# A change to a kernel

A Trainium2 kernel in Tile for eight cores. Each change is traced through the code before it is run; then its result is given, and at the end why.

## The inputs

From the reference program:

~~~python
kernel_name = 'mk_adaln_d1_jaxref_r8_395dfc'
_drawn_inputs = setup_float32
def setup_float32(seed: int=0):
    np.random.seed(seed)
    _w = jnp.asarray
    def _L0_attn_setup():
        import jax, jax.numpy as jnp
        import numpy as np
        HEADS = 16
        KV_HEADS = 4
        DIM_HEAD = 64
        SCALE = DIM_HEAD ** (-0.5)
        def _rotate_half(x):
            x1, x2 = jnp.split(x, 2, axis=-1)
            return jnp.concatenate((-x2, x1), axis=-1)
        def _rope_freqs(n, d):
            inv_freq = 1.0 / 10000.0 ** (jnp.arange(0, d, 2, dtype=jnp.float32) / d)
            freqs = jnp.einsum('i,j->ij', jnp.arange(n, dtype=jnp.float32), inv_freq)
            return jnp.concatenate((freqs, freqs), axis=-1)
        key = jax.random.key(0)
        ks = jax.random.split(key, 4)
        b, n, dim = (2, 256, 128)
        inner = HEADS * DIM_HEAD
        s = dim ** (-0.5)
        return {'x': jax.random.normal(ks[0], (b, n, dim), jnp.float32), 'Wq': jax.random.normal(ks[1], (dim, inner), jnp.float32) * s, 'Wkv': jax.random.normal(ks[2], (dim, DIM_HEAD * KV_HEADS * 2), jnp.float32) * s, 'Wo': jax.random.normal(ks[3], (inner, dim), jnp.float32) * s, 'bo': jnp.zeros((dim,), jnp.float32)}
    _L0_attn_in = _L0_attn_setup()
    def _L0_ffn_setup():
        import jax, jax.numpy as jnp
        import numpy as np
        def _binarize(w):
            alpha = jax.lax.stop_gradient(jnp.mean(jnp.abs(w), axis=1, keepdims=True))
            bw = alpha * jnp.sign(w)
            return w + jax.lax.stop_gradient(bw - w)
        key = jax.random.key(0)
        k1, k2, k3, k4, k5 = jax.random.split(key, 5)
        D, H = (128, 512)
        x = jax.random.normal(k1, (64, 196, D), dtype=jnp.float32)
        w1 = jax.random.normal(k2, (H, D), dtype=jnp.float32) * 0.02
        b1 = jax.random.normal(k3, (H,), dtype=jnp.float32) * 0.02
        w2 = jax.random.normal(k4, (D, H), dtype=jnp.float32) * 0.02
        b2 = jax.random.normal(k5, (D,), dtype=jnp.float32) * 0.02
        return {'x': x, 'w1': w1, 'b1': b1, 'w2': w2, 'b2': b2}
    _L0_ffn_in = _L0_ffn_setup()
    _L0_c = _w((lambda *s: np.random.randn(*s).astype(np.float32) * 0.05)(16, 128))
    _L0_wmod = _w((lambda *s: np.random.randn(*s).astype(np.float32) * 0.05)(128, 6 * 128) * 128 ** (-0.5))
    _d = {'L0_attn_x': _L0_attn_in['x'], 'L0_attn_Wq': _L0_attn_in['Wq'], 'L0_attn_Wkv': _L0_attn_in['Wkv'], 'L0_attn_Wo': _L0_attn_in['Wo'], 'L0_attn_bo': _L0_attn_in['bo'], 'L0_ffn_w1': _L0_ffn_in['w1'], 'L0_ffn_b1': _L0_ffn_in['b1'], 'L0_ffn_w2': _L0_ffn_in['w2'], 'L0_ffn_b2': _L0_ffn_in['b2'], 'L0_c': _L0_c, 'L0_wmod': _L0_wmod}
    _x0 = _d['L0_attn_x']
    _d['L0_attn_x'] = jax.random.normal(jax.random.fold_in(jax.random.key(0), 1), (16, 256, 128), dtype=_x0.dtype)
    del _x0
    return _d
def setup_float32(seed=0):
    import zlib
    import numpy as np
    out = dict(_drawn_inputs(seed))
    spreads = {'L0_attn_bo': (0.0, 0.325)}
    factors = {'L0_ffn_w1': 6.708, 'L0_ffn_b1': 8.0, 'L0_ffn_w2': 6.502, 'L0_ffn_b2': 8.0}
    for name, (base, spread) in spreads.items():
        noise = np.random.default_rng([zlib.crc32(name.encode()), seed]).standard_normal(out[name].shape)
        drawn = base * np.exp(spread * noise) if base else spread * noise
        out[name] = jnp.asarray(drawn.astype(out[name].dtype))
    for name, factor in factors.items():
        out[name] = (out[name] * factor).astype(out[name].dtype)
    return out
def setup_inputs():
    return {k: jnp.asarray(v).astype(jnp.bfloat16) for k, v in setup_float32(0).items()}
~~~

## The kernel

This version passes the check below. Lines that stand in the diff are not repeated here, as marked.

~~~python
import numpy as np
import ml_dtypes
import concourse.bass as bass
import concourse.tile as tile
from concourse import mybir
from concourse.libnrt import (
    PhysicalAddress,
    get_dma_mask_from_physical,
    logical_to_physical_core_id,
)
AF = mybir.ActivationFunctionType
OP = mybir.AluOpType
BF = mybir.dt.bfloat16
F32 = mybir.dt.float32
AX = mybir.AxisListType
# ... lines 16 to 22 stand in the diff
def _consts():
    ident = np.eye(128, dtype=np.float32)
    fold = np.zeros((128, 128), np.float32)
    for m in range(128):
        d = m if m < 64 else (m - 64 + 32) % 64
        fold[d, m] = 1.0
        fold[64 + (d + 32) % 64, m] = 1.0
    freq = 1.0 / 10000.0 ** (np.arange(0, 64, 2, dtype=np.float32) / 64)
    pos = np.array([2 * p + c for c in range(2) for p in range(128)], np.float32)
    ang = np.concatenate([freq, freq])[:, None] * pos[None, :]
    sign = np.where(np.arange(64) < 32, 1.0, -1.0)[:, None]
    table = np.concatenate([np.cos(ang), sign * np.sin(ang)], 0)
    return np.concatenate([ident, fold, table], 1).astype(ml_dtypes.bfloat16)
def kernel(tc, ins, outs):
    nc = tc.nc
    x, cin = ins["L0_attn_x"], ins["L0_c"]
    wq, wkv, wo = ins["L0_attn_Wq"], ins["L0_attn_Wkv"], ins["L0_attn_Wo"]
    w1, w2 = ins["L0_ffn_w1"], ins["L0_ffn_w2"]
    out = outs[0]
    cdram = nc.inline_tensor(_consts(), name="adaln_consts")
# ... lines 43 to 50 stand in the diff
        def T(shape, dt, name):
            return cst.tile(shape, dt, name=name)
        xb = [T([128, 2, 128], BF, f"x{b}") for b in range(2)]
        con = T([128, 512], BF, "con")
        cT = T([128, 2], BF, "cT")
        wmods = T([128, 768], BF, "wmods")
        wqs = [T([128, 4, 2, 64], BF, f"wqs{g}") for g in range(4)]
        wks = T([128, 4, 2, 64], BF, "wks")
        wvs = T([128, 256], BF, "wvs")
        wos = T([128, 8, 128], BF, "wos")
# ... lines 61 to 67 stand in the diff
        rope2 = rope.unsqueeze(1).to_broadcast([128, 2, 256])
        def load_wq(eng, g, d):
# ... lines 70 to 100 stand in the diff
        ca1 = T([128, 2], F32, "ca1")
        cb1 = T([128, 2], F32, "cb1")
        xn = [T([128, 2, 128], BF, f"xn{b}") for b in range(2)]
        hT = [T([128, 256], BF, f"hT{b}") for b in range(2)]
        kk = [T([128, 4, 256], BF, f"kk{b}") for b in range(2)]
        va = [T([128, 2, 4, 65], BF, f"va{b}") for b in range(2)]
        gcl = T([128, 2, 2], F32, "gcl")
        gt = T([128, 2, 2], F32, "gt")
        bg = T([128, 2, 2], F32, "bg")
        dg = T([128, 2, 3, 128], BF, "dg")
        gabc = T([128, 2, 128], BF, "gabc")
        wog = [T([128, 8, 128], BF, f"wog{b}") for b in range(2)]
        al = T([128, 5], F32, "al")
        ag = T([128, 2], F32, "ag")
        sg1 = T([128, 4, 128], BF, "sg1")
        sg2 = T([128, 512], BF, "sg2")
        w1T = T([128, 512], BF, "w1T")
        w2T = [T([128, 4, 128], BF, f"w2T{b}") for b in range(2)]
        qs = [T([128, 8, 2, 256], BF, f"qs{b}") for b in range(2)]
        ob = [T([128, 2, 1024], BF, f"ob{b}") for b in range(2)]
        oT = [T([128, 8, 256], BF, f"oT{b}") for b in range(2)]
# ... lines 122 to 182 stand in the diff
            for i, j in ((0, 2), (1, 5)):
# ... lines 184 to 292 stand in the diff
                    sp = ps_s.tile([128, 2, 256], F32, name="sx", tag="s")
                    for h in range(2):
                        nc.tensor.matmul(out=sp[:, h, :], lhsT=qs[b][:, i, h, qc * 128:(qc + 1) * 128], rhs=kk[b][:, i // 2, :], start=True, stop=True)
                    mx = wrk.tile([128, 2], F32, name="mx", tag="mx")
                    nc.vector.tensor_reduce(out=mx[:], in_=sp[:], axis=AX.X, op=OP.max)
                    nc.vector.tensor_scalar_mul(out=mx[:], in0=mx[:], scalar1=-0.125)
                    pq = wrk.tile([128, 2, 256], BF, name="pq", tag="pq")
                    for h in range(2):
                        nc.scalar.activation(out=pq[:, h, :], in_=sp[:, h, :], func=AF.Exp, scale=0.125, bias=mx[:, h:h + 1])
                    tp = ps_t.tile([128, 2, 2, 128], BF, name="tx", tag="t")
                    for h in range(2):
                        for kc in range(2):
                            nc.tensor.transpose(out=tp[:, h, kc, :], in_=pq[:, h, kc * 128:(kc + 1) * 128], identity=ident)
                    pt = wrk.tile([128, 2, 2, 128], BF, name="pt", tag="pt")
                    nc.vector.tensor_copy(out=pt[:], in_=tp[:])
                    op = ps_o.tile([128, 2, 65], F32, name="ox", tag="o")
                    for h in range(2):
                        for kc in range(2):
                            nc.tensor.matmul(out=op[:, h, :], lhsT=pt[:, h, kc, :], rhs=va[b][:, kc, i // 2, :], start=kc == 0, stop=kc == 1)
                    rc = wrk.tile([128, 2], F32, name="rx", tag="rx")
                    nc.vector.reciprocal(out=rc[:], in_=op[:, :, 64])
# ... lines 314 to 375 stand in the diff
            masks = {}
            arms = []
            for arm in tc.SwitchCoreId([mybir.EngineType.Pool, mybir.EngineType.SP], n=128):
                r = arm.logical % 8
                base = arm.logical - r
                src = int(arm) % 128
                dst = logical_to_physical_core_id(base, arm.node_id_4)
                if r == 0:
                    tot = 0
                    for q in range(1, 8):
                        s = logical_to_physical_core_id(base + q, arm.node_id_4)
                        tot += bin(get_dma_mask_from_physical(s, dst)).count("1")
                    cc.wait_entry_barrier(synchronizes=[land[:]])
                    cc.wait_inc(recv, tot, acquire=[land[:]])
                    ov = out.rearrange("(r b) (p c) d -> r b p (c d)", b=2, c=2)
                    for b in range(2):
                        nc.sync.dma_start(out=ov[0, b], in_=fin[:, b, :])
                    for q in range(1, 8):
                        nc.sync.dma_start(out=ov[q].rearrange("b p f -> p b f"), in_=land[:, q, :].rearrange("p (b f) -> p b f", b=2))
                else:
                    pa = PhysicalAddress.from_phys(dst, node_id=arm.node_id_4)
                    cc.remote_dma(land[:, r, :], fin[:].rearrange("p b f -> p (b f)"), remote_sem=recv, pid=pa.pnc, routing_id=pa.rid,
                                  dma_engine_mask=get_dma_mask_from_physical(src, dst))
~~~

## The check

Each version is built for the chip and then run in the instruction-level simulator with its race detector on. The run must end, and the outputs must be finite and agree with the reference within bounds. A version can fail by a data race, a semaphore race, a deadlock, NaN or inf, wrong values, a read of memory that it has not written, or a refusal by the build. The simulator fills memory that was never written with NaN and refuses most reads of bytes that still belong to an earlier tile. Tile gives a tile its slot at its first write; tiles of one tag take their slots in the order in which the code first writes them, while other ready work may be reordered; a deadlock over slots is found when the kernel is built.

## Change 1, to the kernel above

~~~diff
--- before.py
+++ after.py
@@ -16,7 +16,28 @@
 EPS = 1e-5
 LO, HI = 1e-20, 1e20
 ET = mybir.EngineType
+ORDER = """
+stat0:V mex:A rs0:A msl:V xn0:V mm:P mcp:V tx0:P gate:G ht0:V stat1:V u0_0:P q1:P u0_23:P ur0_0:V sg1:A r1:V
+dga:G u0_1:P cb1:G rs1:A gap:P ur0_1:V q0:P sg2:A ur0_23:V q5:P gabc:A r0:V kp0_0:P tw1:P kc0_0:A ab2:V cw1:A
+s0_1:P q6:P r5:V e0_1:A vp0:P s1_1:P wog1:G r6:V vc0:A q2:P s1_0:P e1_1:A r2:V q3:P kp0_1:P e1_0:A s0_0:P r3:V
+q4:P e0_0:A p1:P r4:V q7:P wog0:G kc0_1:A rc1:V s3_1:P nm1:V s2_1:P e3_1:A p0:P xn1:V kp0_23:P e2_1:A rc0:V
+s2_0:P nm0:V tx1:P kc0_23:A ag:G s3_0:P ht1:V w2a0:G e2_0:A r7:V u1_23:P w2a1:G e3_0:A q14:P ur1_23:V s4_0:P
+bgd:G q15:P e4_0:A s7_1:P r14:V q10:P e7_1:A t0_1:P r15:V s5_0:P oc0_1:A u1_01:P r10:V s4_1:P e5_0:A q8:P
+ur1_01:V p2:P e4_1:A s6_0:P q9:P rc2:V r8:V e6_0:A kp1_01:P s5_1:P r9:V p4:P e5_1:A q13:P s7_0:P nm2:V
+kc1_01:A q12:P r13:V p5:P e7_0:A s9_1:P r12:V q11:P e9_1:A s8_1:P r11:V vp1:P e8_1:A kp1_23:P s8_0:P rc5:V
+vc1:A rc4:V wb1:P nm4:V s11_1:P e8_0:A tw21:P nm5:V p3:P e11_1:A cw21:V s11_0:P rc3:V t4_5:P nm3:V e11_0:A
+p8:P oc4_5:V s9_0:P p11:P rc8:V e9_0:A nm8:V s10_1:P wb0:P ab1:V wo0_1:P e10_1:A p9:P rc11:V s10_0:P kc1_23:A
+al:G nm11:V s6_1:P e10_0:A rc9:V t2_3:P nm9:V p7:P e6_1:A oc2_3:V s14_0:P p10:P rc7:V e14_0:A nm7:V s15_1:P
+t8_9:P rc10:V e15_1:A nm10:V s12_0:P p6:P oc8_9:V e12_0:A s13_0:P rc6:V t10_11:P nm6:V e13_0:A s14_1:P
+oc10_11:V wo2_3:P e14_1:A s13_1:P t6_7:P e13_1:A p14:P oc6_7:V s12_1:P rc14:V p13:P nm14:V e12_1:A s15_0:P
+rc13:V t14:P e15_0:A nm13:V p12:P wo4_5:P oc14:A rc12:V wo6_7:P tbl:A nm12:V p15:P x10:V t12_13:P rc15:V
+wo8_9:P st20:V wo10_11:P oc12_13:A nm15:V pw0:G t15:P wo12_13:P oc15:A wo14:P h20:V wo15:P t20:P x11:V hh0:V
+st21:V hp0_1:P hp0_0:P gl0_2:A ck:V tw20:P pw1:G gl0_3:A cw20:V gl0_0:A h21:V gl0_1:A t21:P fb0:P f0_0:P hh1:V
+f0_1:P f0_2:P f0_3:P hp1_0:P fin0:V bp:P hp1_1:P gl1_0:A bs:V gl1_2:A fb1:P f1_0:P gl1_1:A gl1_3:A f1_1:P
+f1_2:P f1_3:P fin1:V
+""".split()
 GUARD_ENGINES = [ET.PE, ET.Activation, ET.DVE, ET.Pool]
+COMPUTE = {ET.PE, ET.Activation, ET.DVE, ET.Pool}
 def input_shard_spec():
     mesh = ("core_a", "core_b", "hbm")
     return {"L0_attn_x": (mesh, None, None), "L0_c": (mesh, None)}
@@ -43,8 +64,8 @@
     with (
         tc.sbuf_pool(name="cst", bufs=1) as cst,
         tc.sbuf_pool(name="wrk", bufs=2) as wrk,
-        tc.psum_pool(name="ps_s", bufs=3) as ps_s,
-        tc.psum_pool(name="ps_m", bufs=2) as ps_m,
+        tc.psum_pool(name="ps_s", bufs=2) as ps_s,
+        tc.psum_pool(name="ps_m", bufs=3) as ps_m,
         tc.psum_pool(name="ps_o", bufs=2) as ps_o,
         tc.psum_pool(name="ps_t", bufs=1) as ps_t,
     ):
@@ -61,7 +82,7 @@
         w1s = T([128, 4, 128], BF, "w1s")
         w2s = T([128, 512], BF, "w2s")
         vec = T([128, 6], BF, "vec")
-        ones = T([128, 128], BF, "ones")
+        ones = T([128, 512], BF, "ones")
         epst = T([128, 1], F32, "epst")
         mhalf = T([128, 2], F32, "mhalf")
         ident, fold, rope = con[:, 0:128], con[:, 128:256], con[:, 256:512]
@@ -70,31 +91,28 @@
             eng.dma_start(out=wqs[g][:, :, d, :], in_=wq[:, g * 256:(g + 1) * 256].rearrange("k (h e) -> k h e", h=4))
         def load_wk(eng, d):
             eng.dma_start(out=wks[:, :, d, :], in_=wkv[:, 0:256].rearrange("k (h e) -> k h e", h=4))
+        nc.scalar.preload_act_table_set("natural_log_exp_and_others")
         nc.sync.dma_start(out=xb[0][:], in_=x[0].rearrange("(p c) d -> p c d", c=2))
-        nc.scalar.dma_start(out=cT[:], in_=cin.rearrange("b d -> d b"), allow_slow_non_contiguous=True)
-        nc.gpsimd.dma_start(out=wmods[:], in_=ins["L0_wmod"][:, :])
-        nc.sync.dma_start(out=con[:], in_=cdram[:, :])
-        load_wk(nc.scalar, 0)
-        load_wk(nc.sync, 1)
-        load_wq(nc.gpsimd, 0, 0)
-        load_wq(nc.sync, 0, 1)
-        nc.scalar.preload_act_table_set("natural_log_exp_and_others")
+        nc.scalar.dma_start(out=wmods[:], in_=ins["L0_wmod"][:, :])
+        nc.sync.dma_start(out=cT[:], in_=cin.rearrange("b d -> d b"), allow_slow_non_contiguous=True)
+        nc.scalar.dma_start(out=con[:], in_=cdram[:, :])
+        load_wk(nc.sync, 0)
+        load_wk(nc.scalar, 1)
+        load_wq(nc.sync, 0, 0)
+        load_wq(nc.scalar, 0, 1)
         nc.sync.dma_start(out=wvs[:], in_=wkv[:, 256:512])
         nc.sync.dma_start(out=xb[1][:], in_=x[1].rearrange("(p c) d -> p c d", c=2))
-        load_wq(nc.gpsimd, 1, 0)
-        load_wq(nc.sync, 1, 1)
+        for d in range(2):
+            load_wq(nc.sync, 1, d)
+        nc.sync.dma_start(out=w1s[:], in_=w1.rearrange("(p c) d -> p c d", c=4))
+        nc.sync.dma_start(out=w2s[:], in_=w2[:, :])
         for g in (2, 3):
             for d in range(2):
                 load_wq(nc.sync, g, d)
-        nc.sync.dma_start(out=w1s[:], in_=w1.rearrange("(c p) d -> p c d", p=128))
-        nc.sync.dma_start(out=w2s[:], in_=w2[:, :])
         nc.sync.dma_start(out=wos[:], in_=wo.rearrange("(c p) d -> p c d", p=128))
         nc.sync.dma_start(out=vec[:, 0:1], in_=ins["L0_attn_bo"].rearrange("(p o) -> p o", o=1), allow_slow_non_contiguous=True)
         nc.sync.dma_start(out=vec[:, 1:2], in_=ins["L0_ffn_b2"].rearrange("(p o) -> p o", o=1), allow_slow_non_contiguous=True)
-        nc.sync.dma_start(out=vec[:, 2:6], in_=ins["L0_ffn_b1"].rearrange("(c p) -> p c", p=128), allow_slow_non_contiguous=True)
-        nc.vector.memset(epst[:], EPS)
-        nc.vector.memset(ones[:], 1.0)
-        nc.gpsimd.memset(mhalf[:], -0.5)
+        nc.sync.dma_start(out=vec[:, 2:6], in_=ins["L0_ffn_b1"].rearrange("(p c) -> p c", c=4))
         ex = T([128, 2], F32, "ex")
         sc = T([128, 2], BF, "sc")
         mod = T([128, 6, 2], F32, "mod")
@@ -122,61 +140,173 @@
         x1 = [T([128, 2, 128], F32, f"x1{b}") for b in range(2)]
         h2T = [T([128, 256], BF, f"h2T{b}") for b in range(2)]
         rcs = T([128, 16, 2, 2], F32, "rcs")
+        mv = [[T([128, 2, 2], F32, f"mv{j}{b}") for b in range(2)] for j in range(2)]
+        st = [[T([128, 2, 6], F32, f"st{j}{b}") for b in range(2)] for j in range(2)]
+        rs = [[T([128, 2], F32, f"rs{j}{b}") for b in range(2)] for j in range(2)]
+        lg = [T([128, 2], F32, f"lg{b}") for b in range(2)]
+        ve = [T([128, 2], F32, f"ve{b}") for b in range(2)]
+        h2 = [T([128, 2, 128], BF, f"h2{b}") for b in range(2)]
+        hg = [T([128, 4, 256], BF, f"hg{b}") for b in range(2)]
+        w2a = [T([128, 512], BF, f"w2a{b}") for b in range(2)]
+        cl = T([128, 64], F32, "cl")
+        bad = T([128, 64], BF, "bad")
+        bs = T([1, 1], F32, "bs")
         flag = T([1, 1], mybir.dt.int32, "flag")
         fin = T([128, 2, 256], BF, "fin")
         land = T([128, 8, 512], BF, "land")
-        def modulation():
+        ps = {}
+        pTs = {}
+        def copy(e, out, in_):
+            if e == "A":
+                nc.scalar.copy(out=out, in_=in_)
+            else:
+                nc.vector.tensor_copy(out=out, in_=in_)
+        def stats(j, b, src):
+            for c in range(2):
+                nc.vector.bn_stats(out=st[j][b][:, c, :], in_=src[:, c, :])
+            for c in range(2):
+                nc.vector.bn_aggr(out=mv[j][b][:, c, :], in_=st[j][b][:, c, :])
+        def normalize(j, b, src, dst):
+            for c in range(2):
+                nc.vector.tensor_scalar(out=dst[:, c, :], in0=src[:, c, :], scalar1=mv[j][b][:, c, 0:1], scalar2=rs[j][b][:, c:c + 1], op0=OP.subtract, op1=OP.mult)
+        def op_stat(e, b):
+            stats(0, b, xb[b])
+        def op_rs(e, b):
+            nc.scalar.activation(out=lg[b][:], in_=mv[0][b][:, :, 1], func=AF.Ln, bias=epst[:, 0:1])
+            nc.scalar.activation(out=rs[0][b][:], in_=lg[b][:], func=AF.Exp, scale=-0.5)
+        def op_xn(e, b):
+            normalize(0, b, xb[b], xn[b])
+        def transpose2(key, src):
+            tp = ps[key] = ps_t.tile([128, 256], BF, name="tp", tag="t")
+            for c in range(2):
+                nc.tensor.transpose(out=tp[:, c * 128:(c + 1) * 128], in_=src[:, c, :], identity=ident)
+        def op_tx(e, b):
+            transpose2(("tx", b), xn[b])
+        def op_ht(e, b):
+            nc.vector.tensor_scalar(out=hT[b][:], in0=ps.pop(("tx", b))[:], scalar1=ca1[:, b:b + 1], scalar2=mod[:, 0, b:b + 1], op0=OP.mult, op1=OP.add)
+        def op_mex(e):
             nc.scalar.activation(out=ex[:], in_=cT[:], func=AF.Exp, scale=-1.0)
+        def op_msl(e):
             nc.vector.tensor_scalar_add(out=ex[:], in0=ex[:], scalar1=1.0)
             nc.vector.reciprocal(out=ex[:], in_=ex[:])
             nc.vector.tensor_mul(out=sc[:], in0=ex[:], in1=cT[:])
-            mps = ps_t.tile([128, 6, 2], F32, name="mps", tag="t")
+        def op_mm(e):
+            mps = ps["mm"] = ps_t.tile([128, 6, 2], F32, name="mps", tag="t")
             for j in range(6):
                 nc.tensor.matmul(out=mps[:, j, :], lhsT=wmods[:, j * 128:(j + 1) * 128], rhs=sc[:], start=True, stop=True)
+        def op_mcp(e):
+            mps = ps.pop("mm")
+            nc.vector.tensor_scalar_add(out=ca1[:], in0=mps[:, 1, :], scalar1=1.0)
             nc.vector.tensor_copy(out=mod[:], in_=mps[:])
-            nc.vector.tensor_scalar_add(out=ca1[:], in0=mod[:, 1, :], scalar1=1.0)
-            nc.gpsimd.tensor_scalar_add(out=cb1[:], in0=mod[:, 4, :], scalar1=1.0)
-        def layernorm(src, dst, tag, on_pool):
-            mv = wrk.tile([128, 2, 2], F32, name="mv", tag="mv" + tag)
-            for c in range(2):
-                st = wrk.tile([128, 6], F32, name="st", tag="st" + tag)
-                nc.vector.bn_stats(out=st[:], in_=src[:, c, :])
-                nc.vector.bn_aggr(out=mv[:, c, :], in_=st[:])
-            rs = wrk.tile([128, 2], F32, name="rs", tag="rs" + tag)
-            if on_pool:
-                ve = wrk.tile([128, 2], F32, name="ve", tag="ve" + tag)
-                nc.vector.tensor_scalar_add(out=ve[:], in0=mv[:, :, 1], scalar1=EPS)
-                nc.gpsimd.tensor_tensor(out=rs[:], in0=ve[:], in1=mhalf[:], op=OP.pow)
-            else:
-                lg = wrk.tile([128, 2], F32, name="lg", tag="lg" + tag)
-                nc.scalar.activation(out=lg[:], in_=mv[:, :, 1], func=AF.Ln, bias=epst[:, 0:1])
-                nc.scalar.activation(out=rs[:], in_=lg[:], func=AF.Exp, scale=-0.5)
-            for c in range(2):
-                nc.vector.tensor_scalar(out=dst[:, c, :], in0=src[:, c, :], scalar1=mv[:, c, 0:1], scalar2=rs[:, c:c + 1], op0=OP.subtract, op1=OP.mult)
-        def to_hT(src, dst, sc_col, sh_col):
-            tp = ps_t.tile([128, 256], BF, name="tp", tag="t")
-            for c in range(2):
-                nc.tensor.transpose(out=tp[:, c * 128:(c + 1) * 128], in_=src[:, c, :], identity=ident)
-            nc.vector.tensor_scalar(out=dst[:], in0=tp[:], scalar1=sc_col, scalar2=sh_col, op0=OP.mult, op1=OP.add)
-        def project_k(b, gp):
-            u = ps_m.tile([128, 2, 256], F32, name="u", tag="m")
-            for k in range(2):
-                nc.tensor.matmul(out=u[:, k, :], lhsT=wks[:, gp * 2 + k].rearrange("p d e -> p (d e)"), rhs=hT[b][:], start=True, stop=True)
-            ur = wrk.tile([128, 2, 256], BF, name="ur", tag="ur")
-            nc.vector.tensor_mul(out=ur[:], in0=u[:], in1=rope2)
-            kp = ps_m.tile([128, 2, 256], F32, name="kp", tag="m")
-            nc.tensor.matmul(out=kp[:], lhsT=fold, rhs=ur[:], start=True, stop=True)
-            nc.scalar.copy(out=kk[b][:, gp * 2:gp * 2 + 2, :], in_=kp[:])
-        def project_v(b):
-            nc.gpsimd.memset(va[b][:, :, :, 64:65], 1.0)
-            vp = ps_m.tile([128, 2, 256], F32, name="vp", tag="m")
+        def op_u(e, b, g0, n):
+            u = ps["u", b, g0] = ps_m.tile([128, n, 256], F32, name="u", tag="m")
+            for k in range(n):
+                nc.tensor.matmul(out=u[:, k, :], lhsT=wks[:, g0 + k].rearrange("p d e -> p (d e)"), rhs=hT[b][:], start=True, stop=True)
+        def op_ur(e, b, g0, n):
+            ur = ps["ur", b, g0] = wrk.tile([128, n, 256], BF, name="ur", tag="ur", bufs=5)
+            nc.vector.tensor_mul(out=ur[:], in0=ps.pop(("u", b, g0))[:], in1=rope.unsqueeze(1).to_broadcast([128, n, 256]))
+        def op_kp(e, b, g0, n):
+            kp = ps["kp", b, g0] = ps_m.tile([128, n, 256], F32, name="kp", tag="m")
+            nc.tensor.matmul(out=kp[:], lhsT=fold, rhs=ps.pop(("ur", b, g0))[:], start=True, stop=True)
+        def op_kc(e, b, g0, n):
+            copy(e, kk[b][:, g0:g0 + n, :], ps.pop(("kp", b, g0))[:])
+        def op_vp(e, b):
+            vp = ps["vp", b] = ps_m.tile([128, 2, 256], F32, name="vp", tag="m")
             for kc in range(2):
                 nc.tensor.matmul(out=vp[:, kc, :], lhsT=hT[b][:, kc * 128:(kc + 1) * 128], rhs=wvs[:], start=True, stop=True)
-            nc.scalar.copy(out=va[b][:, :, :, 0:64], in_=vp[:].rearrange("p k (g d) -> p k g d", g=4))
-        def front(b):
-            layernorm(xb[b], xn[b], "a", False)
-            to_hT(xn[b], hT[b], ca1[:, b:b + 1], mod[:, 0, b:b + 1])
-        def gates():
+        def op_vc(e, b):
+            copy(e, va[b][:, :, :, 0:64], ps.pop(("vp", b))[:].rearrange("p k (g d) -> p k g d", g=4))
+        def op_q(e, s):
+            b, i = divmod(s, 8)
+            qp = ps["q", s] = ps_m.tile([128, 2, 256], F32, name="qp", tag="m")
+            for h in range(2):
+                nc.tensor.matmul(out=qp[:, h, :], lhsT=wqs[i // 2][:, 2 * (i % 2) + h].rearrange("p d e -> p (d e)"), rhs=hT[b][:], start=True, stop=True)
+        def op_r(e, s):
+            b, i = divmod(s, 8)
+            nc.vector.tensor_mul(out=qs[b][:, i], in0=ps.pop(("q", s))[:], in1=rope2)
+        def op_s(e, s, kc):
+            b, i = divmod(s, 8)
+            if s not in pTs:
+                pTs[s] = wrk.tile([128, 2, 2, 256], BF, name="pT", tag="pT", bufs=16)
+            sp = ps["s", s, kc] = ps_s.tile([128, 512], F32, name="sp", tag="s")
+            nc.tensor.matmul(out=sp[:], lhsT=kk[b][:, i // 2, kc * 128:(kc + 1) * 128], rhs=qs[b][:, i], start=True, stop=True)
+        def op_e(e, s, kc):
+            nc.scalar.activation(out=pTs[s][:, kc].rearrange("p h q -> p (h q)"), in_=ps.pop(("s", s, kc))[:], func=AF.Exp, scale=0.125)
+        def op_p(e, s):
+            b, i = divmod(s, 8)
+            pT = pTs.pop(s)
+            op = ps["p", s] = ps_o.tile([128, 2, 2, 65], F32, name="op", tag="o")
+            for qc in range(2):
+                for h in range(2):
+                    for kc in range(2):
+                        nc.tensor.matmul(out=op[:, qc, h, :], lhsT=pT[:, kc, h, qc * 128:(qc + 1) * 128], rhs=va[b][:, kc, i // 2, :], start=kc == 0, stop=kc == 1)
+        def op_rc(e, s):
+            nc.vector.reciprocal(out=rcs[:, s], in_=ps["p", s][:, :, :, 64])
+        def op_nm(e, s):
+            b, i = divmod(s, 8)
+            nc.vector.tensor_mul(
+                out=ob[b][:, :, i * 128:(i + 1) * 128].rearrange("p q (h d) -> p q h d", h=2),
+                in0=ps.pop(("p", s))[:, :, :, 0:64], in1=rcs[:, s].unsqueeze(3).to_broadcast([128, 2, 2, 64]))
+        def op_t(e, s0, n):
+            b, i0 = divmod(s0, 8)
+            tp = ps["t", s0] = ps_t.tile([128, n, 256], BF, name="tp", tag="t")
+            for ii in range(n):
+                for qc in range(2):
+                    nc.tensor.transpose(out=tp[:, ii, qc * 128:(qc + 1) * 128], in_=ob[b][:, qc, (i0 + ii) * 128:(i0 + ii + 1) * 128], identity=ident)
+        def op_oc(e, s0, n):
+            b, i0 = divmod(s0, 8)
+            copy(e, oT[b][:, i0:i0 + n, :], ps.pop(("t", s0))[:])
+        def op_wb(e, b):
+            wp = ps["w", b] = ps_m.tile([128, 2, 128], F32, name="wp", tag="m")
+            nc.tensor.matmul(out=wp[:], lhsT=ones[:, 0:128], rhs=dg[:, b, 1, :].unsqueeze(1).to_broadcast([128, 2, 128]), start=True, stop=False)
+        def op_wo(e, s0, n):
+            b, i0 = divmod(s0, 8)
+            for i in range(i0, i0 + n):
+                for c in range(2):
+                    nc.tensor.matmul(out=ps["w", b][:, c, :], lhsT=oT[b][:, i, c * 128:(c + 1) * 128], rhs=wog[b][:, i, :], start=False, stop=i == 7 and c == 1)
+        def op_x1(e, b):
+            nc.vector.tensor_add(out=x1[b][:], in0=ps.pop(("w", b))[:], in1=xb[b][:])
+        def op_st2(e, b):
+            stats(1, b, x1[b])
+            nc.vector.tensor_scalar_add(out=ve[b][:], in0=mv[1][b][:, :, 1], scalar1=EPS)
+        def op_pw(e, b):
+            nc.gpsimd.tensor_tensor(out=rs[1][b][:], in0=ve[b][:], in1=mhalf[:], op=OP.pow)
+        def op_h2(e, b):
+            normalize(1, b, x1[b], h2[b])
+        def op_t2(e, b):
+            transpose2(("t2", b), h2[b])
+        def op_hh(e, b):
+            nc.vector.tensor_scalar(out=h2T[b][:], in0=ps.pop(("t2", b))[:], scalar1=cb1[:, b:b + 1], scalar2=mod[:, 3, b:b + 1], op0=OP.mult, op1=OP.add)
+        def op_tbl(e):
+            pass
+        def op_hp(e, b, cp):
+            hp = ps["hp", b, cp] = ps_m.tile([128, 2, 256], F32, name="hp", tag="m")
+            for k in range(2):
+                c = cp * 2 + k
+                nc.tensor.matmul(out=hp[:, k, :], lhsT=w1T[:, c * 128:(c + 1) * 128], rhs=h2T[b][:], start=True, stop=True)
+        def op_gl(e, b, c):
+            nc.scalar.activation(out=hg[b][:, c, :], in_=ps["hp", b, c // 2][:, c % 2, :], func=AF.Gelu, scale=al[:, c:c + 1], bias=vec[:, 2 + c:3 + c])
+        def op_fb(e, b):
+            fp = ps["f", b] = ps_o.tile([128, 2, 128], F32, name="fp", tag="o")
+            nc.tensor.matmul(out=fp[:], lhsT=ones[:, 0:128], rhs=dg[:, b, 2, :].unsqueeze(1).to_broadcast([128, 2, 128]), start=True, stop=False)
+        def op_f(e, b, k):
+            for c in range(2):
+                nc.tensor.matmul(out=ps["f", b][:, c, :], lhsT=hg[b][:, k, c * 128:(c + 1) * 128], rhs=w2T[b][:, k, :], start=False, stop=k == 3 and c == 1)
+        def op_fin(e, b):
+            nc.vector.tensor_add(out=fin[:, b, :], in0=ps.pop(("f", b))[:].rearrange("p c d -> p (c d)"), in1=x1[b][:].rearrange("p c d -> p (c d)"))
+        def op_ck(e):
+            r = rcs[:].rearrange("p s q h -> p (s q h)")
+            nc.vector.tensor_scalar(out=cl[:], in0=r, scalar1=LO, scalar2=HI, op0=OP.max, op1=OP.min)
+            nc.vector.tensor_tensor(out=bad[:], in0=cl[:], in1=r, op=OP.not_equal)
+        def op_bp(e):
+            bp = ps["bp"] = ps_t.tile([1, 64], F32, name="bp", tag="t")
+            nc.tensor.matmul(out=bp[:], lhsT=ones[:, 0:1], rhs=bad[:], start=True, stop=True)
+        def op_bs(e):
+            nc.vector.tensor_reduce(out=bs[:], in_=ps.pop("bp")[:], axis=AX.X, op=OP.add)
+            nc.vector.tensor_copy(out=flag[:], in_=bs[:])
+        def op_cb1(e):
+            nc.gpsimd.tensor_scalar_add(out=cb1[:], in0=mod[:, 4, :], scalar1=1.0)
+        def op_gate(e):
             for i, j in ((0, 2), (1, 5)):
                 nc.gpsimd.tensor_scalar(out=gt[:, i, :], in0=mod[:, j, :], scalar1=0.0, scalar2=2.0, op0=OP.is_ge, op1=OP.mult)
             nc.gpsimd.tensor_scalar_add(out=gt[:], in0=gt[:], scalar1=-1.0)
@@ -184,109 +314,96 @@
                 nc.gpsimd.tensor_mul(out=gcl[:, i, :], in0=gt[:, i, :], in1=mod[:, j, :])
             nc.gpsimd.tensor_scalar_max(out=gcl[:], in0=gcl[:], scalar1=0.25)
             nc.gpsimd.tensor_mul(out=gcl[:], in0=gcl[:], in1=gt[:])
+        def diag(j, b, col):
+            nc.gpsimd.tensor_scalar(out=dg[:, b, j, :], in0=ident, scalar1=col, scalar2=0.0, op0=OP.mult, op1=OP.add)
+        def op_dga(e):
             for b in range(2):
-                nc.gpsimd.tensor_scalar_mul(out=dg[:, b, 0, :], in0=ident, scalar1=gcl[:, 0, b:b + 1])
-            gap = ps_t.tile([128, 2, 128], F32, name="gap", tag="t")
+                diag(0, b, gcl[:, 0, b:b + 1])
+        def op_gap(e):
+            gap = ps["gap"] = ps_t.tile([128, 2, 128], F32, name="gap", tag="t")
             nc.tensor.matmul(out=gap[:], lhsT=ones[:, 0:128], rhs=dg[:, :, 0, :], start=True, stop=True)
-            nc.scalar.copy(out=gabc[:], in_=gap[:])
-            for b in range(2):
-                nc.gpsimd.tensor_mul(out=wog[b][:], in0=wos[:], in1=gabc[:, b, :].unsqueeze(1).to_broadcast([128, 8, 128]))
+        def op_gabc(e):
+            copy(e, gabc[:], ps.pop("gap")[:])
+        def op_wog(e, b):
+            nc.gpsimd.tensor_mul(out=wog[b][:], in0=wos[:], in1=gabc[:, b, :].unsqueeze(1).to_broadcast([128, 8, 128]))
+        def op_bgd(e):
             for i in range(2):
                 nc.gpsimd.tensor_scalar(out=bg[:, i, :], in0=gcl[:, i, :], scalar1=vec[:, i:i + 1], scalar2=None, op0=OP.mult)
             for b in range(2):
-                nc.gpsimd.tensor_scalar_mul(out=dg[:, b, 1, :], in0=ident, scalar1=bg[:, 0, b:b + 1])
-                nc.gpsimd.tensor_scalar_mul(out=dg[:, b, 2, :], in0=ident, scalar1=bg[:, 1, b:b + 1])
-        def binarize():
-            nc.vector.tensor_reduce(out=al[:, 0:4], in_=w1s[:], axis=AX.X, op=OP.add, apply_absolute_value=True)
-            nc.vector.tensor_reduce(out=al[:, 4:5], in_=w2s[:], axis=AX.X, op=OP.add, apply_absolute_value=True)
+                diag(1, b, bg[:, 0, b:b + 1])
+                diag(2, b, bg[:, 1, b:b + 1])
+        def op_ab1(e):
+            eng = nc.gpsimd if e == "G" else nc.vector
+            eng.tensor_reduce(out=al[:, 0:4], in_=w1s[:], axis=AX.X, op=OP.add, apply_absolute_value=True)
+        def op_ab2(e):
+            eng = nc.gpsimd if e == "G" else nc.vector
+            eng.tensor_reduce(out=al[:, 4:5], in_=w2s[:], axis=AX.X, op=OP.add, apply_absolute_value=True)
+        def op_sg1(e):
             nc.scalar.sign(out=sg1[:], in_=w1s[:])
+        def op_sg2(e):
             nc.scalar.sign(out=sg2[:], in_=w2s[:])
+        def op_al(e):
             nc.gpsimd.tensor_scalar(out=al[:, 0:4], in0=al[:, 0:4], scalar1=1.0 / 128, scalar2=None, op0=OP.mult)
+        def op_ag(e):
             nc.gpsimd.tensor_scalar(out=ag[:], in0=gcl[:, 1, :], scalar1=al[:, 4:5], scalar2=1.0 / 512, op0=OP.mult, op1=OP.mult)
-            for c in range(4):
-                nc.gpsimd.tensor_scalar_mul(out=sg1[:, c, :], in0=sg1[:, c, :], scalar1=al[:, c:c + 1])
-            tw = ps_t.tile([128, 512], BF, name="tw", tag="t")
+        def op_w2a(e, b):
+            nc.gpsimd.tensor_scalar(out=w2a[b][:], in0=sg2[:], scalar1=ag[:, b:b + 1], scalar2=0.0, op0=OP.mult, op1=OP.add)
+        def op_tw1(e):
+            tw = ps["tw1"] = ps_t.tile([128, 512], BF, name="tw", tag="t")
             for c in range(4):
                 nc.tensor.transpose(out=tw[:, c * 128:(c + 1) * 128], in_=sg1[:, c, :], identity=ident)
-            nc.vector.tensor_copy(out=w1T[:], in_=tw[:])
+        def op_cw1(e):
+            copy(e, w1T[:], ps.pop("tw1")[:])
+        def op_tw2(e, b):
+            tw = ps["tw2", b] = ps_t.tile([128, 512], BF, name="tw", tag="t")
+            for c in range(4):
+                nc.tensor.transpose(out=tw[:, c * 128:(c + 1) * 128], in_=w2a[b][:].rearrange("d (p c) -> d c p", c=4)[:, c, :], identity=ident)
+        def op_cw2(e, b):
+            copy(e, w2T[b][:].rearrange("p c d -> p (c d)"), ps.pop(("tw2", b))[:])
+        table = {}
+        for b in range(2):
+            for n, f in (("stat", op_stat), ("rs", op_rs), ("xn", op_xn), ("tx", op_tx), ("ht", op_ht), ("vp", op_vp), ("vc", op_vc),
+                         ("wb", op_wb), ("x1", op_x1), ("st2", op_st2), ("pw", op_pw), ("h2", op_h2), ("t2", op_t2), ("hh", op_hh),
+                         ("fb", op_fb), ("fin", op_fin), ("wog", op_wog), ("w2a", op_w2a), ("tw2", op_tw2), ("cw2", op_cw2)):
+                table[f"{n}{b}"] = (f, b)
+            for g in ("0", "1", "01", "23"):
+                for n, f in (("u", op_u), ("ur", op_ur), ("kp", op_kp), ("kc", op_kc)):
+                    table[f"{n}{b}_{g}"] = (f, b, int(g[0]), len(g))
+            for k in range(4):
+                table[f"gl{b}_{k}"] = (op_gl, b, k)
+                table[f"f{b}_{k}"] = (op_f, b, k)
+            for cp in range(2):
+                table[f"hp{b}_{cp}"] = (op_hp, b, cp)
+        for s in range(16):
+            for n, f in (("q", op_q), ("r", op_r), ("p", op_p), ("rc", op_rc), ("nm", op_nm)):
+                table[f"{n}{s}"] = (f, s)
+            for kc in range(2):
+                table[f"s{s}_{kc}"] = (op_s, s, kc)
+                table[f"e{s}_{kc}"] = (op_e, s, kc)
+            for n, f in (("t", op_t), ("oc", op_oc), ("wo", op_wo)):
+                table[f"{n}{s}"] = (f, s, 1)
+                table[f"{n}{s}_{s + 1}"] = (f, s, 2)
+        for n, f in (("mex", op_mex), ("msl", op_msl), ("mm", op_mm), ("mcp", op_mcp), ("tbl", op_tbl), ("ck", op_ck), ("bp", op_bp), ("bs", op_bs),
+                     ("cb1", op_cb1), ("gate", op_gate), ("dga", op_dga), ("gap", op_gap), ("gabc", op_gabc), ("bgd", op_bgd), ("ab1", op_ab1), ("ab2", op_ab2),
+                     ("sg1", op_sg1), ("sg2", op_sg2), ("al", op_al), ("ag", op_ag), ("tw1", op_tw1), ("cw1", op_cw1)):
+            table[n] = (f,)
+        def run(name, e):
+            f, *args = table[name]
+            f(e, *args)
+        with tc.manual_schedule(engines=COMPUTE):
+            nc.vector.memset(ones[:], 1.0)
+            nc.vector.memset(epst[:], EPS)
+            nc.gpsimd.memset(mhalf[:], -0.5)
             for b in range(2):
-                w2a = wrk.tile([128, 512], BF, name="w2a", tag="w2a")
-                nc.gpsimd.tensor_scalar_mul(out=w2a[:], in0=sg2[:], scalar1=ag[:, b:b + 1])
-                tw = ps_t.tile([128, 512], BF, name="tw", tag="t")
-                for c in range(4):
-                    nc.tensor.transpose(out=tw[:, c * 128:(c + 1) * 128], in_=w2a[:, c * 128:(c + 1) * 128], identity=ident)
-                nc.vector.tensor_copy(out=w2T[b][:].rearrange("p c d -> p (c d)"), in_=tw[:])
-        def q_stage(s):
-            b, i = divmod(s, 8)
-            qp = ps_m.tile([128, 2, 256], F32, name="qp", tag="m")
-            for h in range(2):
-                nc.tensor.matmul(out=qp[:, h, :], lhsT=wqs[i // 2][:, 2 * (i % 2) + h].rearrange("p d e -> p (d e)"), rhs=hT[b][:], start=True, stop=True)
-            nc.vector.tensor_mul(out=qs[b][:, i], in0=qp[:], in1=rope2)
-        pTs = {}
-        def s_stage(s):
-            b, i = divmod(s, 8)
-            pT = wrk.tile([128, 2, 2, 256], BF, name="pT", tag="pT", bufs=3)
-            pTs[s] = pT
-            for kc in range(2):
-                sp = ps_s.tile([128, 512], F32, name="sp", tag="s")
-                nc.tensor.matmul(out=sp[:], lhsT=kk[b][:, i // 2, kc * 128:(kc + 1) * 128], rhs=qs[b][:, i], start=True, stop=True)
-                nc.scalar.activation(out=pT[:, kc].rearrange("p h q -> p (h q)"), in_=sp[:], func=AF.Exp, scale=0.125)
-        def pv_stage(s):
-            b, i = divmod(s, 8)
-            pT = pTs.pop(s)
-            op = ps_o.tile([128, 2, 2, 65], F32, name="op", tag="o")
-            for qc in range(2):
-                for h in range(2):
-                    for kc in range(2):
-                        nc.tensor.matmul(out=op[:, qc, h, :], lhsT=pT[:, kc, h, qc * 128:(qc + 1) * 128], rhs=va[b][:, kc, i // 2, :], start=kc == 0, stop=kc == 1)
-            nc.vector.reciprocal(out=rcs[:, s], in_=op[:, :, :, 64])
-            nc.vector.tensor_mul(
-                out=ob[b][:, :, i * 128:(i + 1) * 128].rearrange("p q (h d) -> p q h d", h=2),
-                in0=op[:, :, :, 0:64], in1=rcs[:, s].unsqueeze(3).to_broadcast([128, 2, 2, 64]))
-        def o_stage(b, i0):
-            tp = ps_t.tile([128, 2, 256], BF, name="tp", tag="t")
-            for ii in range(2):
-                for qc in range(2):
-                    nc.tensor.transpose(out=tp[:, ii, qc * 128:(qc + 1) * 128], in_=ob[b][:, qc, (i0 + ii) * 128:(i0 + ii + 1) * 128], identity=ident)
-            nc.vector.tensor_copy(out=oT[b][:, i0:i0 + 2, :], in_=tp[:])
-        def proj_begin(b):
-            wp = ps_m.tile([128, 2, 128], F32, name="wp", tag="m")
-            nc.tensor.matmul(out=wp[:], lhsT=ones[:, 0:128], rhs=dg[:, b, 1, :].unsqueeze(1).to_broadcast([128, 2, 128]), start=True, stop=False)
-            return wp
-        def proj_part(b, wp, i0, n, last):
-            for i in range(i0, i0 + n):
-                for c in range(2):
-                    nc.tensor.matmul(out=wp[:, c, :], lhsT=oT[b][:, i, c * 128:(c + 1) * 128], rhs=wog[b][:, i, :], start=False, stop=last and i == i0 + n - 1 and c == 1)
-        def tail_a(b, wp):
-            nc.vector.tensor_add(out=x1[b][:], in0=wp[:], in1=xb[b][:])
-            h2 = wrk.tile([128, 2, 128], BF, name="h2", tag="h2")
-            layernorm(x1[b], h2, "b", True)
-            to_hT(h2, h2T[b], cb1[:, b:b + 1], mod[:, 3, b:b + 1])
-        def tail_b(b):
-            hg = wrk.tile([128, 4, 256], BF, name="hg", tag="hg")
-            for cp in range(2):
-                hp = ps_m.tile([128, 2, 256], F32, name="hp", tag="m")
-                for k in range(2):
-                    c = cp * 2 + k
-                    nc.tensor.matmul(out=hp[:, k, :], lhsT=w1T[:, c * 128:(c + 1) * 128], rhs=h2T[b][:], start=True, stop=True)
-                    nc.scalar.activation(out=hg[:, c, :], in_=hp[:, k, :], func=AF.Gelu, bias=vec[:, 2 + c:3 + c])
-            fp = ps_o.tile([128, 2, 128], F32, name="fp", tag="o")
-            nc.tensor.matmul(out=fp[:], lhsT=ones[:, 0:128], rhs=dg[:, b, 2, :].unsqueeze(1).to_broadcast([128, 2, 128]), start=True, stop=False)
-            for k in range(4):
-                for c in range(2):
-                    nc.tensor.matmul(out=fp[:, c, :], lhsT=hg[:, k, c * 128:(c + 1) * 128], rhs=w2T[b][:, k, :], start=False, stop=k == 3 and c == 1)
-            nc.vector.tensor_add(out=fin[:, b, :], in0=fp[:].rearrange("p c d -> p (c d)"), in1=x1[b][:].rearrange("p c d -> p (c d)"))
-        def check_range():
-            cl = wrk.tile([128, 64], F32, name="cl", tag="cl")
-            r = rcs[:].rearrange("p s q h -> p (s q h)")
-            nc.vector.tensor_scalar(out=cl[:], in0=r, scalar1=LO, scalar2=HI, op0=OP.max, op1=OP.min)
-            bad = wrk.tile([128, 64], BF, name="bad", tag="bad")
-            nc.vector.tensor_tensor(out=bad[:], in0=cl[:], in1=r, op=OP.not_equal)
-            bp = ps_t.tile([1, 64], F32, name="bp", tag="t")
-            nc.tensor.matmul(out=bp[:], lhsT=ones[:, 0:1], rhs=bad[:], start=True, stop=True)
-            bs = wrk.tile([1, 1], F32, name="bs", tag="bs")
-            nc.vector.tensor_reduce(out=bs[:], in_=bp[:], axis=AX.X, op=OP.add)
-            nc.vector.tensor_copy(out=flag[:], in_=bs[:])
+                nc.gpsimd.memset(va[b][:, :, :, 64:65], 1.0)
+            warm = ps_t.tile([128, 512], F32, name="warm", tag="t")
+            for _ in range(9):
+                nc.tensor.matmul(out=warm[:], lhsT=ones[:, 0:128], rhs=ones[:], start=True, stop=True)
+            for item in ORDER:
+                name, e = item.split(":")
+                if name == "fin1":
+                    vals = nc.values_load(flag[0:1, 0:1], engines=GUARD_ENGINES, min_val=0, max_val=8192)
+                run(name, e)
         def exact_attention(b):
             for i in range(8):
                 for qc in range(2):
@@ -314,62 +431,29 @@
                     nc.vector.tensor_mul(
                         out=ob[b][:, qc, i * 128:(i + 1) * 128].rearrange("p (h d) -> p h d", h=2),
                         in0=op[:, :, 0:64], in1=rc[:].unsqueeze(2).to_broadcast([128, 2, 64]))
-            for i in range(0, 8, 2):
-                o_stage(b, i)
-        with tc.manual_schedule(engines={mybir.EngineType.Activation}):
-            modulation()
-            front(0)
-            project_k(0, 0)
-            q_stage(0)
-            s_stage(0)
-            q_stage(1)
-            project_v(0)
-            q_stage(2)
-            s_stage(1)
-            wps = [None, None]
-            for s in range(16):
-                b, i = divmod(s, 8)
-                if s + 3 < 16:
-                    q_stage(s + 3)
-                if s == 14:
-                    wps[1] = proj_begin(1)
-                    proj_part(1, wps[1], 0, 6, False)
-                if s + 2 < 16:
-                    s_stage(s + 2)
-                pv_stage(s)
-                if i % 2 == 1:
-                    o_stage(b, i - 1)
-                if s == 1:
-                    project_k(0, 1)
-                if s == 2:
-                    front(1)
-                if s == 3:
-                    project_k(1, 0)
-                    project_v(1)
-                if s == 4:
-                    project_k(1, 1)
-                if s == 5:
-                    gates()
-                if s == 6:
-                    binarize()
-                if s == 9:
-                    wps[0] = proj_begin(0)
-                    proj_part(0, wps[0], 0, 8, True)
-                    tail_a(0, wps[0])
-            proj_part(1, wps[1], 6, 2, True)
-            tail_a(1, wps[1])
-            check_range()
-            tail_b(0)
-            tail_b(1)
-        vals = nc.values_load(flag[0:1, 0:1], engines=GUARD_ENGINES, min_val=0, max_val=8192)
+            for s in range(8 * b, 8 * b + 8, 2):
+                op_t("P", s, 2)
+                op_oc("V", s, 2)
         with tc.If(vals > 0):
             for b in range(2):
                 exact_attention(b)
-                wp = proj_begin(b)
-                proj_part(b, wp, 0, 8, True)
-                tail_a(b, wp)
+                op_wb("P", b)
+                op_wo("P", 8 * b, 8)
+                op_x1("V", b)
+                op_st2("V", b)
+                op_pw("G", b)
+                op_h2("V", b)
+                op_t2("P", b)
+                op_hh("V", b)
             for b in range(2):
-                tail_b(b)
+                for cp in range(2):
+                    op_hp("P", b, cp)
+                    op_gl("A", b, 2 * cp)
+                    op_gl("A", b, 2 * cp + 1)
+                op_fb("P", b)
+                for k in range(4):
+                    op_f("P", b, k)
+                op_fin("V", b)
         with tc.collective(replica_groups=[list(range(8))], shared_outs=[land[:]], sems=1) as cc:
             (recv,) = cc.sems
             nsem = 0
~~~

### Trace

1. Hunks in order.
- ORDER and COMPUTE: a fixed list of named operations, each with an engine letter.
- Pools: `ps_s` goes 3 to 2 buffers, `ps_m` 2 to 3. `ones` grows to [128, 512].
- Loads: `wmods`, `con`, `wks`, `wqs` and `cT` change queues. `w1s` becomes "(p c) d -> p c d", and `vec[:, 2:6]` becomes "(p c) -> p c".
- New `cst` tiles: `mv`, `st`, `rs`, `lg`, `ve`, `h2`, `hg`, `w2a`, `cl`, `bad`, `bs`.
- Stages become `op_*` functions sharing `ps` and `pTs`. The w1 scale moves into Gelu's `scale`.
- `manual_schedule(engines=COMPUTE)` fixes four engines. Nine warm matmuls are added, and `values_load` moves ahead of `fin1`.
- The fallback `tc.If` branch is rebuilt from the same functions.

2. Space. PSUM buffers are 2 + 3 + 2 + 1 = 8. The largest tiles, [128, 2, 256] and [128, 512] in F32, are 2 KiB, one bank each. In SBUF, `pT` takes 16 × 2048 = 32 KiB and `ur` 5 × 1 KiB. The big fixed tiles are `qs` 16 KiB, `ob`, `oT` and `land` 8 KiB each, and `kk`, `wog`, `hg`, `wqs` 4 KiB each. The total stays near 130 KiB, far below about 208.

3. Does the one-slot tag "t" deadlock? Four engines have fixed order, so on this tag it is enough that each new "t" tile has the previous tile's reader earlier in the list. The pairs run: warm (no reader), mm/mcp, tx0/ht0, gap/gabc, tw1/cw1, tx1/ht1, t0_1/oc0_1, tw21/cw21, t4_5/oc4_5, t2_3/oc2_3, t8_9/oc8_9, t10_11/oc10_11, t6_7/oc6_7, t14/oc14, t12_13/oc12_13, t15/oc15, t20/hh0, tw20/cw20, t21/hh1, bp/bs. In each case the reader stands before the next writer; at the end, `t21:P fb0:P f0_0:P hh1:V` comes before `bp:P`. No cycle arises on this tag.

4. Tag "m", three slots.
- First trips: u0_0, q1, u0_23 fill all three. ur0_0 and r1 free two before u0_1. ur0_1 precedes q0, and ur0_23 precedes q5.
- Middle: u1_23, q14, ur1_23, q15, r14, q10, r15, u1_01 hold two at most.
- Late: kp1_23, wb1 and wb0 are all live together, three. `kc1_23:A` then frees one, and no new "m" tile is written until x10 and x11 have freed both accumulators. hp0_1 and hp0_0 follow, then hp1_0. hp1_1 comes after gl0_2/gl0_3 have read hp0_1 and gl0_0/gl0_1 have read hp0_0.
The count never passes three.

5. Tag "s", two slots. s0_1/e0_1; s1_1 and s1_0, then e1_1, e1_0; s0_0/e0_0; s3_1 and s2_1, then e3_1, e2_1. In the middle, s5_0 and s4_1 precede e5_0, e4_1. At the end, s12_1/e12_1 and s15_0/e15_0. Each third writer follows an exponential that frees a slot.

Tag "o": p2 and p4, nm2, then p5; nm4 before p3; p8 and p11, nm8, then p9; nm12 before p15. fb0 and fb1 follow nm15. Two suffice.

6. Is anything read before its writer in the list?
- Queries and keys: s0_1 follows kc0_0 and r0; s3_1 follows kc0_1 and r3; s4_0 and s7_1 follow kc0_23. s9_1 follows kc1_01 and r9; s14_0 follows kc1_23 and r14. q14 follows ht1.
- Values: p1 follows both e1 halves and vc0; p8 follows both e8 halves and vc1; p15 follows e15_1 and e15_0.
- Outputs: t2_3 follows nm2 and nm3, t12_13 follows nm12 and nm13, t15 follows nm15.
- Weights: wb1 and wb0 follow bgd; wo0_1 follows oc0_1 and wog0; w2a0 follows ag, which follows ab2 and gate; gl0_2 follows al, which follows ab1; hp0 follows cw1; f0_0 follows cw20.
All q, r, p, rc, nm from 0 to 15 occur, so `ck` reads a complete `rcs`.

7. Do dictionary names collide? `t20` comes from "t2" plus b=0; the "t" series stops at 15. `st20`, `x10`, `h20`, `tw20` are likewise distinct. New tile names such as "h20" and "rs00" differ from "h2T0" and "rcs". `ur` keys pair up: (0,0), (0,1), (0,2), (1,2), (1,0), five allocations in five slots.

8. Does the hidden-index relayout agree across both FFN matrices? `w1s[p, c]` holds row 4p + c, so `w1T` column c·128 + p is row 4p + c, and `hp` partition p, chunk c is that unit. `al[p, c]` is the same row's absolute sum over 128. The bias "(p c) -> p c" with c=4 gives b1[4p + c]. `w2a[b][:].rearrange("d (p c) -> d c p", c=4)[:, c, :]` takes columns 4p + c, so `w2T[:, k, :]` pairs with `hg[:, k]`. Gelu(al·(sign·h) + b1) equals the former product with alpha inside the weight. The layouts match.

9. Accumulators. `op_wb` starts its [128, 2, 128] bank with `start=True`; the parts use `start=False`. Stop requires i == 7 and c == 1, reached in wo6_7 and wo15, each last for its batch. Two "m" accumulators are open together, but in separate slots, hence separate banks, so one start clears none of the other's bits. `fb` works alike, and stops at f*_3.

10. Operand rules. The Trainium skill's PSUM page bars GpSimd from PSUM. The Pool operations read `mod`, `gt`, `gcl`, `ident`, `gabc`, `wos`, `sg2`, `bg`, `ag`, `ve`, `mhalf`, `al`, `vec`, all SBUF. Gelu now has an F32 pointer scale beside a BF16 pointer bias. The skill's Vector page demands equal dtypes for two pointer scalars, but that concerns VectorE; the skill's ScalarE page permits per-partition pointer operands for both scale and bias and does not say they must share a dtype. This stays a small uncertainty with the builder. The strided transpose input steps along the free dimension only, so partitions still come from dim 0.

11. `values_load` before fin1: flag is written by `bs:V`, earlier in the list, and bp needs `bad` from ck. PE and ACT have finished their listed work at that point, so waiting for flag blocks nothing that bs needs. fin1 then needs f1_3, already issued. The If body touches `fin` only after fin1 in program order, and the collective reads `fin` afterwards.

12. Warm matmuls: `ones` is set by `nc.vector.memset(ones[:], 1.0)` first; each of the nine has `start=True, stop=True`, and nobody reads the tile. mm overwrites the slot from the same engine, so no cross-engine bank conflict appears.

13. Weighing. The riskiest new access is the fixed order over a single "t" slot and three "m" slots; `hh1:V` ahead of `bp:P` and `kc1_23:A` after wb0 close it. The remaining doubt is a builder limit, such as mixed scalar dtypes on Gelu. No fault followed from any step, so the forecast is a pass.

Verdict before the run: it passes the check (chance of passing: 85 in 100).

### Result

The version passed the check.

## Why change 1 passed

A near version deadlocked:

~~~text
concourse.bass_interp.DeadlockException: Deadlock detected!
Tile ur_299 (needed by I-300, InstTensorTensor from kernel.py::207) is waiting for a slot of tag 'ur' (without tag= or offset=, a tile's tag is its name) of pool 'wrk' (bufs=2); all of that tag's slots are held by ur_280, ur_293.
Tile kp_306 (needed by I-307, InstMatmult from kernel.py::210) is waiting for a slot of tag 'm' of pool 'ps_m' (bufs=3); all of that tag's slots are held by qp_295, qp_301, u_277.
If the tiles on a line above must be live at the same time, raise bufs= for their tag or give some of them another tag.
[cut]
~~~

From that version to this one:

~~~diff
--- before.py
+++ after.py
@@ -204,5 +204,5 @@
                 nc.tensor.matmul(out=u[:, k, :], lhsT=wks[:, g0 + k].rearrange("p d e -> p (d e)"), rhs=hT[b][:], start=True, stop=True)
         def op_ur(e, b, g0, n):
-            ur = ps["ur", b, g0] = wrk.tile([128, n, 256], BF, name="ur", tag="ur")
+            ur = ps["ur", b, g0] = wrk.tile([128, n, 256], BF, name="ur", tag="ur", bufs=5)
             nc.vector.tensor_mul(out=ur[:], in0=ps.pop(("u", b, g0))[:], in1=rope.unsqueeze(1).to_broadcast([128, n, 256]))
         def op_kp(e, b, g0, n):
~~~

The place that the message reports is the opening stretch, where the listed orders of PE and DVE meet the `ur` and `m` slots. The list runs `ur0_0:V`, `r1:V`, `ur0_1:V`, `ur0_23:V`, `r0:V` on DVE and `q0:P q5:P kp0_0:P` on PE. Three `ur` tiles are therefore written before `kp0_0`, the first reader of any.

The near version left the tag at the pool's `bufs=2`. The numbers in the message rise in the order of the list (u_277, ur_280, ur_293, qp_295, ur_299, qp_301, kp_306), so `ur_280` and `ur_293` are ur0_0 and ur0_1, and `ur_299` is ur0_23. It waits for kp0_0 to free a slot. `kp_306`, kp0_0, waits for an `m` slot, held by `qp_295` (q0), `qp_301` (q5) and `u_277` (u0_23). u0_23 is freed only by ur0_23, and r0, which frees q0, stands behind ur0_23 on DVE. r5 stands later still. The circle closes.

`tag="ur", bufs=5` gives each of the five allocations its own slot, so ur0_23 runs, frees u0_23, and kp0_0 takes that bank. The peak live count is three.

The kernel before the change had two `ur` slots too, but `project_k` wrote `u`, `ur` and `kp` consecutively and only Activation was scheduled by hand. The deciding rule, slots taken in code order and held until readers finish, comes from the message and the stated Tile behaviour.

The trace in hindsight. The forecast was right. Step 7 decided it: the keys "(0,0), (0,1), (0,2), (1,2), (1,0)" make five allocations for five slots, so no `ur` write waits. Step 4 supplied the other half: it noted that "ur0_23 precedes q5", and q5 precedes kp0_0, so ur0_23 frees an `m` slot ahead of kp0_0. Neither step joined the two into the circle that the near version met, and step 13 named `t` and `m` as riskiest but left out `ur`, the tag that the near version had too few slots for. The pass settles step 10's doubt about an F32 scale beside a BF16 bias for the build and the simulator; a chip was not run.

To carry over. When a change fixes the order of several engines by hand, count for each tag how many tiles are written before the first reader in that order, and follow a waiting write through the other tags' slots that it would have freed.
